# A change to a kernel

A Trainium2 kernel in raw Bass. Each change is traced through the code before it is run; then its result is given, and at the end why.

## The inputs

From the reference program:

~~~python
kernel_name = 'mk_adj_preln_d4_adj_512_2d96b9'
~~~

The reference program's inputs, by name, type and shape:

~~~text
x: float32 [3327, 512]
adj: int32 [3327, 3327]
L0_gnn_W_self: float32 [512, 512]
L0_gnn_b_self: float32 [512]
L0_gnn_W_nb: float32 [512, 512]
L0_gnn_b_nb: float32 [512]
L0_gnn_W_comb: float32 [1024, 512]
L0_gnn_b_comb: float32 [512]
L1_gnn_W: float32 [8, 512, 64]
L1_gnn_a: float32 [8, 128]
L2_gnn_W: float32 [4, 128, 128]
L2_gnn_a: float32 [4, 256]
L3_gnn_W: float32 [512, 512]
L3_gnn_a1: float32 [512]
L3_gnn_a2: float32 [512]
~~~

## The kernel

This version passes the check below. Parts that the changes do not touch are left out, as marked.

~~~python
import concourse.bass as bass
from concourse import mybir
from contextlib import ExitStack
N, D, P = 3327, 512, 128
NT = 26
NEG = -9000000000000000.0
HEADS = [1, 8, 4, 1]
FP32 = mybir.dt.float32
I32 = mybir.dt.int32
ALU = mybir.AluOpType
ACT = mybir.ActivationFunctionType
AX = mybir.AxisListType
class Turns:
    def __init__(self, nc, ctx, name):
        self.sems = {(e, n): ctx.enter_context(nc.semaphore(f"{name}_{e}{n}")) for e in ENGINES for n in (1, 16)}
        self.items = []
        self.last = None
    def turn(self, engine, fn, amount=1):
        item = {"engine": engine, "fn": fn, "amount": amount, "wait": None, "to": None}
        if self.last is not None:
            n = self.last["amount"]
            self.last["to"] = item["wait"] = self.sems[engine, n]
        self.items.append(item)
        self.last = item
    def dma(self, fn):
        self.turn("sync", fn, 16)
    def loop(self, count, body):
        self.turn("sync", None)
        outer, self.items = self.items, []
        start = {"engine": "sync", "fn": None, "amount": 1, "wait": None, "to": None}
        self.items.append(start)
        self.last = start
        body()
        self.turn("sync", None)
        inner, self.items = self.items, outer
        self.items.append({"engine": "loop", "count": count, "items": inner})
        after = {"engine": "sync", "fn": None, "amount": 1, "wait": None, "to": None}
        self.items.append(after)
        self.last = after
    def emit(self, e, name, items=None, i=None):
        for item in self.items if items is None else items:
            if item["engine"] == "loop":
                if any(x["engine"] == name for x in item["items"]):
                    with e.Fori(0, item["count"]) as k:
                        self.emit(e, name, item["items"], k)
                continue
            if item["engine"] != name:
                continue
            if item["wait"] is not None:
                e.wait_ge(item["wait"], 16 if item["wait"] is self.sems[name, 16] else 1)
                e.sem_clear(item["wait"])
            last = item["fn"](e, i) if item["fn"] else None
            if item["to"] is not None:
                if last is None:
                    e.sem_inc(item["to"], 1)
# ... lines 56 to 68 stand in the diff
    def rows(x):
        return x.rearrange("(k p) o -> p k o", p=P)
    def transposed(dst, src):
        for k in range(4):
            def tr(e, i, k=k):
                for c in range(4):
                    last = e.transpose(ps[:, c * P:(c + 1) * P], src[:, c, k * P:(k + 1) * P], ident)
                return last
            T.turn("tensor", tr)
            T.turn("vector", lambda e, i, k=k: e.tensor_copy(dst[:, k, :], ps))
    for which, (w, b, half) in enumerate([("W_nb", "b_nb", 1), ("W_self", "b_self", 0)]):
        T.dma(lambda e, i, w=w: e.dma_start(A, rows(dr[w])))
        T.dma(lambda e, i, half=half: e.dma_start(B, rows(dr["W_comb"][half * D:(half + 1) * D, :])))
        T.dma(lambda e, i, b=b: e.dma_start(g["bcol"], dr[b].rearrange("(k p) -> p k", p=P), allow_slow_non_contiguous=True))
        transposed(C, A)
        for k in range(4):
            def mm(e, i, k=k):
                for c in range(4):
                    last = e.matmul(ps, C[:, c, k * P:(k + 1) * P], B[:, c, :], start=c == 0, stop=c == 3)
# ... lines 88 to 90 left out
        T.dma(lambda e, i, which=which: e.dma_start(dr["PW"][which], A.rearrange("p k o -> p (k o)")))
        def mb(e, i, which=which):
            for c in range(4):
                last = e.matmul(pr[0:1, :], g["bcol"][:, c:c + 1], B[:, c, :],
# ... lines 95 to 97 left out
    T.dma(lambda e, i: e.dma_start(row[0:1, 1, :], dr["b_comb"].rearrange("(a n) -> a n", a=1)))
    T.turn("vector", lambda e, i: e.tensor_tensor(row[0:1, 0, :], pr[0:1, :], row[0:1, 1, :], ALU.add))
    T.dma(lambda e, i: e.dma_start(dr["PB"], row[0:1, 0, :]))
    def scores(l):
        F = D // HEADS[l]
        for s in range(2):
            if l < 3:
                src = dr[f"a{l}"][:, s * F:(s + 1) * F].rearrange("(q h) o -> q h o", q=1)
                dst = row[0:1, 0, :].rearrange("q (h o) -> q h o", o=F)
            else:
                src, dst = dr[f"a3{s}"].rearrange("(q o) -> q o", q=1), row[0:1, 0, :]
            T.dma(lambda e, i, src=src, dst=dst: e.dma_start(dst, src))
            T.turn("tensor", lambda e, i: e.matmul(ps, g["ones"][0:1, :], row[0:1, 0, :], start=True, stop=True))
# ... lines 111 to 117 stand in the diff
        T.dma(lambda e, i, h=h: e.dma_start(A[:, :, h * 64:(h + 1) * 64],
                                            dr["W1"][h].rearrange("(k p) o -> p k o", p=P)))
    scores(1)
    T.dma(lambda e, i: e.dma_start(B[:, :, 0:P], dr["W2"].rearrange("h p o -> p h o")))
    parts = [[(0, 1), (1, -1), (2, -1), (3, -1)], [(1, 1), (0, 1), (3, -1), (2, 1)],
             [(2, 1), (3, 1), (0, 1), (1, -1)], [(3, 1), (2, -1), (1, 1), (0, 1)]]
    for q in range(4):
        for b in range(4):
            c, sign = parts[q][b]
            dst = A[:, b, :].rearrange("p (h q o) -> p h q o", h=4, q=4)[:, :, q, :]
            T.turn("vector", lambda e, i, dst=dst, c=c, sign=sign: e.tensor_scalar(
                dst, B[:, :, c * 32:(c + 1) * 32], float(sign), None, ALU.mult))
    scores(2)
# ... lines 131 to 133 left out
def chain_dense(T, nc, g, dr):
    f = g["f"]
    ident, ps, ps2, ps3 = g["ident"], g["ps"], g["ps2"], g["ps3"]
    WE = g["WE"]
    hT = f(0, 4 * N).rearrange("p (k n) -> p k n", n=N)
    WH = f(13312, 26 * D).rearrange("p (t o) -> p t o", o=D)
    base = 13312 * 2
    DB, U = f(base, N), f(base + 3328, N)
    ADJ = f(base + 6656, N).bitcast(I32)
    V = f(base + 9984, N)
    PT = f(base + 13312, NT * P).rearrange("p (t i) -> p t i", i=P)
# ... lines 145 to 148 left out
    XT, YT, VT, H, HT, BI = (f(b2 + D * k, D) for k in range(6))
    W = f(b2 + 3328, 4 * D).rearrange("p (k o) -> p k o", k=4)
    W2 = f(b2 + 3328 + 4 * D, 4 * D).rearrange("p (k o) -> p k o", k=4)
    st = g["small"]
    WDB = f(x0, 4 * P).rearrange("p (k i) -> p k i", i=P)
# ... lines 154 to 171 left out
    for l in range(4):
        NH, F = HEADS[l], D // HEADS[l]
        T.dma(lambda e, i, l=l: e.dma_start(W.rearrange("p k o -> p (k o)"), dr["PW"][0 if l == 0 else l + 1]))
# ... lines 175 to 179 left out
        def nodes(l=l, NH=NH):
# ... lines 181 to 187 left out
            def tr(e, i):
                for k in range(4):
                    last = e.transpose(ps[:, k * P:(k + 1) * P], H[:, k * P:(k + 1) * P], ident)
# ... lines 191 to 193 left out
            for k in range(4):
                T.dma(lambda e, i, k=k: e.dma_start(dr["HT"][k, :, at(e, i)], HT[:, k * P:(k + 1) * P]))
            def product(w, n, to):
                def mm(e, i):
                    for k in range(4):
                        last = e.matmul(ps[:, 0:n], HT[:, k * P:(k + 1) * P], w(k), start=k == 0, stop=k == 3)
                    return last
                T.turn("tensor", mm)
            product(lambda k: W[:, k, :], D, None)
            T.turn("vector", lambda e, i: e.tensor_copy(YT, ps))
            T.dma(lambda e, i: e.dma_start(dr["WH"][at(e, i), :], YT))
            if l == 0:
                product(lambda k: W2[:, k, :], D, None)
# ... lines 207 to 213 stand in the diff
        for k in range(4):
            T.dma(lambda e, i, k=k: e.dma_start(hT[:, k, :], dr["HT"][k, :, 0:N]))
        T.dma(lambda e, i: e.dma_start(WH[:, 0:NT - 1, :], dr["WH"][0:(NT - 1) * P, :].rearrange("(t p) o -> p t o", p=P)))
        T.dma(lambda e, i: e.dma_start(WH[0:N - (NT - 1) * P, NT - 1, :], dr["WH"][(NT - 1) * P:N, :]))
# ... lines 218 to 224 stand in the diff
                        for k in range(4):
                            last = e.matmul(ps[:, 0:n], WDB[:, k, :], hT[:, k, j:j + n], start=k == 0, stop=k == 3)
                        return last
                    T.turn("tensor", db)
                    T.turn("vector", lambda e, i, j=j, n=n: e.tensor_copy(DB[:, j:j + n], ps[:, 0:n]))
            def rows(l=l, h=h, F=F):
                T.dma(lambda e, i: e.dma_start(ADJ, dr["adj"][at(e, i), :]))
                if l == 0:
                    T.turn("vector", lambda e, i: e.tensor_scalar(U, ADJ, 0.0, None, ALU.is_gt))
                    T.turn("vector", lambda e, i: e.tensor_reduce(st[:, 10:11], U, AX.X, ALU.add))
                    T.turn("vector", lambda e, i: e.tensor_scalar(st[:, 10:11], st[:, 10:11], 1.0, None, ALU.max))
                else:
                    T.dma(lambda e, i: e.dma_start(st[:, 15:16], dr["S"][at(e, i), h:h + 1], allow_slow_non_contiguous=True))
# ... lines 238 to 250 left out
                for c in range(0, NT, 4):
                    js = [(j, min(P, N - j * P)) for j in range(c, min(c + 4, NT))]
                    def tr(e, i, js=js, c=c):
                        for j, n in js:
                            last = e.transpose(ps[0:n, (j - c) * P:(j - c + 1) * P], U[:, j * P:j * P + n], ident)
                        return last
                    T.turn("tensor", tr)
                    full = [j for j, n in js if n == P]
                    T.turn("vector", lambda e, i, c=c, m=len(full): e.tensor_copy(
                        PT[:, c:c + m, :], ps[:, 0:m * P].rearrange("p (t i) -> p t i", i=P)))
                    for j, n in js[len(full):]:
                        T.turn("vector", lambda e, i, j=j, n=n, c=c: e.tensor_copy(
                            PT[0:n, j, :], ps[0:n, (j - c) * P:(j - c + 1) * P]))
                def mm(e, i):
                    for j in range(NT):
                        n = min(P, N - j * P)
                        last = e.matmul(ps2[:, 0:F], PT[0:n, j, :], WH[0:n, j, h * F:(h + 1) * F],
                                        start=j == 0, stop=j == NT - 1)
                    return last
                T.turn("tensor", mm)
                T.turn("vector", lambda e, i: e.tensor_scalar(V[:, 0:F], ps2[:, 0:F], st[:, 12:13], None, ALU.mult))
# ... lines 272 to 277 stand in the diff
def program(nc, ins, out):
    dr = {k: ins[v] for k, v in _W.items()}
    dr.update(x=ins["x"], adj=ins["adj"], out=out)
    with ExitStack() as ctx:
        def scratch(name, shape):
            return nc.dram_tensor(name, shape, FP32, kind="Internal").ap()
        dr["PW"] = scratch("PW", [5, P, 4 * D])
        dr["PB"] = scratch("PB", [1, D])
        dr["XS"] = scratch("XS", [3, N, D])
        dr["Y"] = scratch("Y", [N, D])
        dr["V"] = scratch("V", [N, D])
# ... lines 289 to 297 stand in the diff
        g = {"f": f, "arena_words": words, "ident": misc[:, 0:128], "ones": misc[:, 128:256],
             "WE": misc[:, 256:448].rearrange("p (l k h) -> p l k h", l=3, k=4),
# ... lines 300 to 318 stand in the diff
    import concourse.bacc as _bacc
    from concourse import mybir as _mybir
    from concourse.bass_utils import run_bass_kernel_spmd as _run
    nc = _bacc.Bacc("TRN2", target_bir_lowering=False, num_devices=1)
    arrays, args = {}, {}
    for name in _INS:
        a = _np.ascontiguousarray(inputs[name])
        arrays[f"in_{name}"] = a
        args[name] = nc.dram_tensor(f"in_{name}", a.shape, _mybir.dt.from_np(a.dtype), kind="ExternalInput").ap()
    out = nc.dram_tensor("out_0", (N, D), _mybir.dt.float32, kind="ExternalOutput").ap()
    program(nc, args, out)
    r = _run(nc, [arrays], core_ids=[0])
    return r.results[0]["out_0"]
~~~

## The check

Each version is built for the chip and then run in the instruction-level simulator with its race detector on. The run must end, and the outputs must be finite and agree with the reference within bounds. A version can fail by a data race, a semaphore race, a deadlock, NaN or inf, wrong values, a read of memory that it has not written, or a refusal by the build. The simulator fills memory that was never written with NaN and refuses most reads of bytes that still belong to an earlier tile.

## Change 1, to the kernel above

~~~diff
--- before.py
+++ after.py
@@ -56,13 +56,18 @@
                 else:
                     last.then_inc(item["to"], item["amount"])
 ENGINES = ["sync", "tensor", "vector", "scalar", "gpsimd"]
-def rsqrt_steps(y, var, hv, t):
+def rsqrt_steps(y, var, hv, t, wide=False):
     guess = float(0x5F3759DF - (1 << 30) - (1 << 22))
     yield lambda e: e.tensor_scalar(hv, var, 1e-5, -0.5, ALU.add, ALU.mult)
     yield lambda e: e.tensor_scalar(y.bitcast(I32), hv.bitcast(I32), -0.5, guess, ALU.mult, ALU.add)
     for _ in range(3):
-        yield lambda e: e.tensor_scalar(t, hv, y, y, ALU.mult, ALU.mult)
-        yield lambda e: e.tensor_scalar(y, t, 1.5, y, ALU.add, ALU.mult)
+        if wide:
+            yield lambda e: e.tensor_tensor(t, y, y, ALU.mult)
+            yield lambda e: e.tensor_tensor(t, t, hv, ALU.mult)
+            yield lambda e: e.scalar_tensor_tensor(y, t, 1.5, y, ALU.add, ALU.mult)
+        else:
+            yield lambda e: e.tensor_scalar(t, hv, y, y, ALU.mult, ALU.mult)
+            yield lambda e: e.tensor_scalar(y, t, 1.5, y, ALU.add, ALU.mult)
 def chain_prep(T, nc, g, dr):
     ident, A, B, C, ps = g["ident"], g["wa"], g["wb"], g["wc"], g["ps"]
     WE, row, pr = g["WE"], g["brow"], g["ps2"]
@@ -111,7 +116,7 @@
             for k in range(4):
                 T.turn("vector", lambda e, i, k=k: e.tensor_tensor(C[:, k, :], A[:, k, :], ps, ALU.mult))
             T.turn("vector", lambda e, i, s=s: e.tensor_reduce(
-                WE[:, l - 1, :, s * 8:s * 8 + HEADS[l]],
+                WE[:, l - 1, :, 8 - s * 8:8 - s * 8 + HEADS[l]],
                 C.rearrange("p k (h o) -> p k h o", o=F), AX.X, ALU.add))
         T.dma(lambda e, i: e.dma_start(dr["PW"][l + 1], A.rearrange("p k o -> p (k o)")))
     for h in range(8):
@@ -207,7 +212,7 @@
                 T.turn("vector", lambda e, i: e.tensor_tensor(YT, ps, BI, ALU.add))
                 T.dma(lambda e, i: e.dma_start(dr["V"][at(e, i), :], YT))
             else:
-                product(lambda k: WE[:, l - 1, k, 0:NH], NH, None)
+                product(lambda k: WE[:, l - 1, k, 8:8 + NH], NH, None)
                 T.turn("vector", lambda e, i: e.tensor_copy(st[:, 16:16 + NH], ps[:, 0:NH]))
                 T.dma(lambda e, i: e.dma_start(dr["S"][at(e, i), 0:NH], st[:, 16:16 + NH], allow_slow_non_contiguous=True))
         T.loop(NT, nodes)
@@ -218,7 +223,7 @@
         for h in range(NH):
             if l:
                 T.turn("vector", lambda e, i, l=l, h=h: e.tensor_copy(
-                    WDB, WE[:, l - 1, :, 8 + h:9 + h].broadcast_to([P, 4, P])))
+                    WDB, WE[:, l - 1, :, h:h + 1].broadcast_to([P, 4, P])))
                 for j in range(0, N, D):
                     n = min(D, N - j)
                     def db(e, i, j=j, n=n):
@@ -272,6 +277,596 @@
                 T.dma(lambda e, i: e.dma_start(dr["Y"][at(e, i), h * F:(h + 1) * F], V[:, 0:F]))
             T.loop(NT, rows)
     T.loop(NT, lambda: add_layer(4, dr["out"]))
+BF16 = mybir.dt.bfloat16
+FP16 = mybir.dt.float16
+U8 = mybir.dt.uint8
+U32 = mybir.dt.uint32
+NC = 5
+NK = 16
+SEG = 416
+NSEG = 8
+ROW = 520
+FAR = 4096.0
+class Queues:
+    def __init__(self, nc, ctx):
+        self.nc, self.ctx = nc, ctx
+        self.sem = {e: ctx.enter_context(nc.semaphore(f"q_{e}")) for e in ENGINES[1:]}
+        self.count = dict.fromkeys(self.sem, 0)
+        self.slots = {}
+        self.marks = {}
+        self.items = {e: [] for e in ENGINES}
+    def op(self, engine, fn, key=None):
+        if key is not None:
+            self.count[engine] += 1
+            assert key not in self.marks, key
+            self.marks[key] = (self.sem[engine], self.count[engine])
+        self.items[engine].append((fn, self.sem[engine] if key is not None else None, 1))
+    def dma(self, engine, fn, slot, key):
+        if slot not in self.slots:
+            self.slots[slot] = [self.ctx.enter_context(self.nc.semaphore(f"d_{slot}")), 0]
+        s = self.slots[slot]
+        s[1] += 16
+        self.marks[key] = (s[0], s[1])
+        self.items[engine].append((fn, s[0], 16))
+    def wait(self, engine, *keys):
+        for key in keys:
+            self.items[engine].append((None, key, 0))
+    def emit(self, e, name):
+        met = {}
+        for fn, x, n in self.items[name]:
+            if fn is None:
+                sem, value = self.marks[x]
+                if met.get(id(sem), 0) < value:
+                    met[id(sem)] = value
+                    e.wait_ge(sem, value)
+            else:
+                last = fn(e)
+                if x is not None:
+                    last.then_inc(x, n)
+class Thread:
+    def __init__(self):
+        self.ops = []
+    def __call__(self, fn, *after, key=None, dep=True):
+        self.ops.append((fn, after, key, dep))
+def merged(Q, *threads):
+    threads = [t for t in threads if t.ops]
+    at = sorted(((n + 0.5) / len(t.ops), k, n) for k, t in enumerate(threads) for n in range(len(t.ops)))
+    last = {}
+    for _, k, n in at:
+        fn, after, key, dep = threads[k].ops[n]
+        if dep and n:
+            Q.wait("vector", last[k])
+        Q.wait("vector", *after)
+        last[k] = ("v", Q.count["vector"])
+        Q.op("vector", fn, last[k])
+        if key is not None:
+            Q.marks[key] = Q.marks[last[k]]
+def sparse(Q, nc, g, dr):
+    f, psum = g["f"], g["psum"]
+    ident, WE, SEL = g["ident"], g["WE"], g["sel"]
+    V, S, T, G, SP = "vector", "scalar", "tensor", "gpsimd", "sync"
+    HALF = NSEG * SEG // 2
+    NG = 4
+    at = [0]
+    def take(n, shape=None, dt=None):
+        v = f(at[0], n)
+        at[0] += n
+        if dt is not None:
+            v = v.bitcast(dt)
+        return v if shape is None else v.rearrange(shape[0], **shape[1])
+    X = take(NT * D, ("p (t o) -> p t o", dict(o=D)))
+    Sb = take(NT * 160, ("p (t e) -> p t e", dict(t=NT)), U8)
+    STb = take(NT * 160, ("p (t e) -> p t e", dict(t=NT)), U8)
+    K1 = take(NT * 20, ("p (t c k) -> p t c k", dict(c=NC, k=NK)), U8)
+    WL = [take(4 * D, ("p (k o) -> p k o", dict(k=4))) for _ in range(2)]
+    IDX = take(NT * 6, ("p (t c) -> p t c", dict(c=6)), U32)
+    SM = take(2 * NT * 16, ("p (a t h) -> p a t h", dict(a=2, h=16)))
+    R = take(NT * 18, ("p (t c) -> p t c", dict(c=18)))
+    NEGM = take(NT * NK, ("p (t k) -> p t k", dict(k=NK)))
+    DEG, END, FL, RDEG, HS = take(NT), take(NT), take(NT), take(NT), take(4 * NT, ("p (k t) -> p k t", dict(k=4)))
+    UPPER = take(P)
+    I128, K16, EC, ROWID = take(P), take(NK), take(NC), take(1)
+    hsum, mrow = take(4), take(ROW)
+    small = [take(20) for _ in range(2)]
+    fl = take(4)
+    H = take(D)
+    HT = [take(D, ("p (k i) -> p k i", dict(k=4))) for _ in range(2)]
+    WO = [take(ROW) for _ in range(2)]
+    shared = at[0]
+    ADJ = [take(N + 1) for _ in range(3)]
+    IO = take(HALF // 2, None, FP16)
+    MARK = [take(HALF, None, FP16) for _ in range(2)]
+    CAND, CAND2 = take(64), take(64)
+    VO = take(D)
+    tmp16 = take(NK)
+    kk, colf, z5 = take(NC), take(NC), take(NC)
+    tmp80 = take(NC * NK, ("p (c k) -> p c k", dict(c=NC)))
+    E640, A640, STF = take(640), take(320, None, FP16), take(640)
+    ST6, MV = take(NT * 6, ("p (t c) -> p t c", dict(c=6))), take(NT * 2, ("p (t c) -> p t c", dict(c=2)))
+    RS, NM, HV, TT = take(NT), take(NT), take(NT), take(NT)
+    assert at[0] <= g["arena_words"], at[0]
+    at[0] = shared
+    GB = [take(NC * ROW, ("p (c o) -> p c o", dict(c=NC))) for _ in range(NG)]
+    PG = [take(D) for _ in range(3)]
+    ST32 = take(640)
+    DK = take(NC * NK * 8)
+    EM = take(NK * 8)
+    U5 = take(NC * 8, ("p (c h) -> p c h", dict(c=NC)))
+    P2 = [take(NC * 8, ("p (c h) -> p c h", dict(c=NC))) for _ in range(2)]
+    Y = take(D)
+    VT = [take(D) for _ in range(2)]
+    Y2 = VT[0]
+    rden, u8 = take(8), take(8)
+    assert at[0] <= g["arena_words"], at[0]
+    p_ell, p_q, p_t, p_den, p_small = psum[:, 0, :], psum[:, 1, :], psum[:, 4, :], psum[:, 7, :], psum[:, 7, :]
+    p_num = [psum[:, 2, :], psum[:, 3, :]]
+    p_wh = psum[:, 5:7, :].rearrange("p b o -> p (b o)")
+    def rows(t):
+        return min(P, N - t * P)
+    def parts(t):
+        return [(0, P)] if t < NT - 1 else [(0, 112), (112, rows(t))]
+    def pool(fn, key, *after):
+        if pool.last:
+            Q.wait(G, pool.last)
+        Q.wait(G, *after)
+        Q.op(G, fn, key)
+        pool.last = key
+    pool.last = None
+    def iota(out, pattern, base, mult, key):
+        pool(lambda e: e.iota(out, pattern=pattern, base=base, channel_multiplier=mult,
+                              allow_small_or_imprecise_dtypes=True), key)
+    def pieces(engine, dst, src, t, slot, key):
+        keys = []
+        for q, (a, b) in enumerate(parts(t)):
+            Q.dma(engine, lambda e, a=a, b=b: e.dma_start(dst(a, b), src(a, b)), f"{slot}_{q}", (*key, q))
+            keys.append((*key, q))
+        return keys
+    def done(key, t):
+        return [(*key, q) for q in range(len(parts(t)))]
+    def load_adj(t):
+        if t >= 3:
+            Q.wait(SP, ("mark", t - 3))
+        if t == NT - 1:
+            Q.wait(SP, "adjpad")
+        buf = ADJ[t % 3].bitcast(I32)
+        pieces(SP, lambda a, b: buf[a:b, 0:N], lambda a, b: dr["adj"][t * P + a:t * P + b, :], t, f"adj{t % 3}", ("adj", t))
+    def weights(l, key):
+        slot, which = {0: (0, 0), 10: (1, 1), 1: (0, 2), 2: (1, 3), 3: (0, 4)}[l]
+        Q.dma(SP, lambda e: e.dma_start(WL[slot].rearrange("p k o -> p (k o)"), dr["PW"][which]), f"wl{slot}", key)
+    pool(lambda e: e.memset(X[96:P, NT - 1, :], 0.0), "xpad")
+    for m in range(2):
+        pool(lambda e, m=m: e.memset(MARK[m], 0.0), ("mark0", m))
+    iota(IO, [[1, HALF]], 1, 0, "io")
+    iota(E640, [[1, 640]], 0, 0, "e640")
+    iota(I128, [[1, P]], 1, 0, "i128")
+    iota(K16, [[1, NK]], 0, 0, "k16")
+    iota(EC, [[P, NC]], 0, 1, "ec")
+    iota(ROWID, [[0, 1]], 1, 1, "rowid")
+    pool(lambda e: e.memset(UPPER, 1.0), "upper0")
+    pool(lambda e: e.affine_select(out=UPPER, in_=UPPER, compare_op=ALU.is_gt, fill=0.0, base=0,
+                                   pattern=[[1, P]], channel_multiplier=-1), "upper")
+    pool(lambda e: e.memset(mrow, 0.0), "mrow0")
+    pool(lambda e: e.memset(SM.rearrange("p a t h -> p (a t h)"), 0.0), "sm0")
+    load_adj(0)
+    Q.dma(SP, lambda e: e.dma_start(X[:, 0:13, :], dr["x"][0:13 * P, :].rearrange("(t p) o -> p t o", p=P)), "xa", "xa")
+    load_adj(1)
+    Q.dma(SP, lambda e: e.dma_start(X[:, 13:25, :], dr["x"][13 * P:25 * P, :].rearrange("(t p) o -> p t o", p=P)), "xb", "xb")
+    Q.wait(SP, "xpad")
+    pieces(SP, lambda a, b: X[a:b, NT - 1, :], lambda a, b: dr["x"][(NT - 1) * P + a:(NT - 1) * P + b, :], NT - 1, "xc", ("xc",))
+    load_adj(2)
+    weights(0, ("w", 0))
+    weights(10, ("w", 10))
+    Q.wait(SP, "mrow0")
+    Q.dma(SP, lambda e: e.dma_start(dr["T"][0][N:N + 1, :], mrow[0:1, 0:D]), "zero", "zero")
+    Q.dma(SP, lambda e: e.dma_start(g["brow"][0:1, 0, :], dr["PB"]), "bias", "bias")
+    norm = Thread()
+    for t in range(NT):
+        norm(lambda e, t=t: e.bn_stats(ST6[:, t, :], X[:, t, :]),
+             *(["xa"] if t == 0 else ["xb"] if t == 13 else done(("xc",), t) + ["xpad"] if t == NT - 1 else []), dep=False)
+    for t in range(NT):
+        norm(lambda e, t=t: e.bn_aggr(MV[:, t, :], ST6[:, t, :]), dep=t == 0)
+    for fn in rsqrt_steps(RS, MV[:, :, 1], HV, TT, True):
+        norm(fn)
+    norm(lambda e: e.scalar_tensor_tensor(NM, MV[:, :, 0], -1.0, RS, ALU.mult, ALU.mult), key="ln0")
+    merged(Q, norm)
+    def node_h(t, m, scale, bias, *after):
+        n = rows(t)
+        Q.wait(S, *after)
+        if m:
+            Q.wait(S, ("tr", m - 1))
+        Q.op(S, lambda e: e.activation(H[0:n, :], X[0:n, t, :], ACT.Relu, bias=bias[0:n, :], scale=scale[0:n, :]), ("h", m))
+    def node_tr(t, m):
+        n = rows(t)
+        Q.wait(T, ("h", m))
+        if m:
+            Q.wait(T, ("ht", m - 1))
+        for k in range(4):
+            Q.op(T, lambda e, k=k: e.transpose(p_t[:, k * P:k * P + n], H[0:n, k * P:(k + 1) * P], ident[0:n, 0:n]),
+                 ("tr", m) if k == 3 else None)
+    def node_ht(t, m, sums):
+        n = rows(t)
+        ht = HT[m % 2]
+        Q.wait(S, ("tr", m))
+        if m >= 2:
+            Q.wait(S, ("proj", m - 2))
+        if sums:
+            for k in range(4):
+                Q.op(S, lambda e, k=k: e.activation(ht[:, k, 0:n], p_t[:, k * P:k * P + n], ACT.Copy,
+                                                    accum_out=HS[:, k, t:t + 1]), ("ht", m) if k == 3 else None)
+        else:
+            Q.op(S, lambda e: e.activation(ht[:, :, 0:n], p_t.rearrange("p (k i) -> p k i", k=4)[:, :, 0:n], ACT.Copy),
+                 ("ht", m))
+    def mark(t):
+        Q.wait(S, *done(("adj", t), t), ("mark0", t % 2))
+        if t >= 2:
+            Q.wait(S, ("scan", t - 2))
+        Q.op(S, lambda e: e.activation(MARK[t % 2][:, 0:N], ADJ[t % 3].bitcast(I32)[:, 0:N], ACT.Sign), ("mark", t))
+    def scan(t):
+        v = Thread()
+        mk = MARK[t % 2]
+        v(lambda e: e.tensor_tensor(mk.rearrange("p (a n) -> p a n", a=2), mk.rearrange("p (a n) -> p a n", a=2),
+                                    IO.unsqueeze(1).broadcast_to([P, 2, HALF]), ALU.mult), ("mark", t), "io")
+        for s in range(NSEG):
+            v(lambda e, s=s: e.max(CAND[:, s * 8:s * 8 + 8], mk[:, s * SEG:(s + 1) * SEG]), dep=s == 0,
+              key=("scan", t) if s == NSEG - 1 else None)
+        r = R[:, t, :]
+        v(lambda e: e.tensor_scalar(CAND2[:, 32:64], CAND[:, 32:64], 0.0, float(HALF), ALU.is_gt, ALU.mult))
+        v(lambda e: e.tensor_reduce(FL[:, t:t + 1], CAND.rearrange("p (s k) -> p s k", k=8)[:, :, 7], AX.X, ALU.max), dep=False)
+        v(lambda e: e.tensor_tensor(CAND[:, 32:64], CAND[:, 32:64], CAND2[:, 32:64], ALU.add))
+        v(lambda e: e.max(r[:, 0:8], CAND))
+        v(lambda e: e.match_replace(CAND2, r[:, 0:8], CAND, 0.0))
+        v(lambda e: e.max(r[:, 8:16], CAND2))
+        v(lambda e: e.tensor_scalar(tmp16, r[:, 0:16], 0.0, 0.0, ALU.is_gt, ALU.add, accum_out=DEG[:, t:t + 1]))
+        v(lambda e: e.tensor_scalar(tmp16[:, 0:1], DEG[:, t:t + 1], 0.0, float(N + 1), ALU.is_equal, ALU.mult))
+        v(lambda e: e.tensor_scalar(DEG[:, t:t + 1], DEG[:, t:t + 1], 1.0, None, ALU.max), key=("deg", t))
+        v(lambda e: e.tensor_tensor(r[:, 0:1], r[:, 0:1], tmp16[:, 0:1], ALU.add), dep=False)
+        v(lambda e: e.tensor_copy(r[:, 17:18], ROWID), "rowid", dep=False)
+        v(lambda e: e.tensor_scalar(NEGM[:, t, :], K16, DEG[:, t:t + 1], -1e30, ALU.is_ge, ALU.mult), "k16", dep=False,
+          key=("r", t))
+        return v
+    def off(t):
+        Q.wait(T, ("deg", t), "upper")
+        if t:
+            Q.wait(T, ("end", t - 1))
+        Q.op(T, lambda e: e.matmul(p_small[:, 0:1], UPPER, DEG[:, t:t + 1], start=True, stop=True), ("off", t))
+    def lists(t):
+        v = Thread()
+        r = R[:, t, :]
+        v(lambda e: e.tensor_copy(r[:, 16:17], p_small[:, 0:1]), ("off", t), ("r", t))
+        v(lambda e: e.tensor_tensor(END[:, t:t + 1], DEG[:, t:t + 1], p_small[:, 0:1], ALU.add), key=("end", t), dep=False)
+        v(lambda e: e.tensor_scalar(A640, E640, r[:, 16:17], None, ALU.is_ge), "e640")
+        v(lambda e: e.scalar_tensor_tensor(STF, E640, END[:, t:t + 1], A640, ALU.is_lt, ALU.mult),
+          *([("stb", t - 1), ("edges", t - 1)] if t else []), key=("stf", t))
+        pe = p_q[:, 0:NC * 18].rearrange("p (c k) -> p c k", k=18)
+        v(lambda e: e.tensor_tensor(kk, EC, pe[:, :, 16], ALU.subtract), ("edges", t), "ec")
+        v(lambda e: e.tensor_tensor(K1[:, t, :, :], K16.unsqueeze(1).broadcast_to([P, NC, NK]),
+                                    kk.unsqueeze(2).broadcast_to([P, NC, NK]), ALU.is_equal))
+        v(lambda e: e.tensor_tensor(Sb[:, t, :].rearrange("p (c i) -> p c i", c=NC), I128.unsqueeze(1).broadcast_to([P, NC, P]),
+                                    pe[:, :, 17:18].broadcast_to([P, NC, P]), ALU.is_equal), "i128", dep=False)
+        v(lambda e: e.tensor_tensor(tmp80, K1[:, t, :, :], pe[:, :, 0:NK], ALU.mult), key=("sb", t))
+        v(lambda e: e.tensor_reduce(colf, tmp80, AX.X, ALU.add))
+        v(lambda e: e.tensor_scalar(z5, colf, 0.0, FAR, ALU.is_equal, ALU.mult))
+        v(lambda e: e.scalar_tensor_tensor(IDX[:, t, 0:NC], colf, -1.0, z5, ALU.add, ALU.add), key=("idx", t))
+        return v
+    def edges(t):
+        Q.wait(T, ("stf", t))
+        if t:
+            Q.wait(T, ("sb", t - 1))
+        for c in range(NC):
+            Q.op(T, lambda e, c=c: e.matmul(p_q[:, c * 18:(c + 1) * 18], STF[:, c * P:(c + 1) * P], R[:, t, :], start=True, stop=True),
+                 ("edges", t) if c == NC - 1 else None)
+    def stb(t):
+        Q.wait(S, ("stf", t))
+        Q.op(S, lambda e: e.activation(STb[:, t, :], STF, ACT.Copy), ("stb", t))
+    def own(t, which):
+        n = rows(t)
+        key = ("pa", "pb")[which]
+        Q.wait(T, ("ht", t), ("w", 10 * which), "bias")
+        if t:
+            Q.wait(T, (("wo", "vo")[which], t - 1))
+        dst = p_num[which]
+        for k in range(4):
+            last = k == 3 and which == 0
+            Q.op(T, lambda e, k=k, last=last: e.matmul(dst[0:n, :], HT[t % 2][:, k, 0:n], WL[which][:, k, :], start=k == 0,
+                                                       stop=last), (key, t) if last else None)
+        if which:
+            Q.op(T, lambda e: e.matmul(dst[0:n, :], g["ones"][0:1, 0:n], g["brow"][0:1, 0, :], start=False, stop=True), (key, t))
+            Q.marks["proj", t] = Q.marks[key, t]
+    def own_out(t, which):
+        n = rows(t)
+        buf = VO if which else WO[0]
+        dst = p_num[which]
+        name = ("tout", "vout")[which]
+        Q.wait(S, (("pa", "pb")[which], t))
+        if t:
+            Q.wait(S, *done((name, 0, t - 1), t - 1))
+        Q.op(S, lambda e: e.activation(buf[0:n, 0:D], dst[0:n, :], ACT.Copy), (("wo", "vo")[which], t))
+        Q.wait(SP, (("wo", "vo")[which], t))
+        to = dr["V"] if which else dr["T"][0]
+        pieces(SP, lambda a, b: to[t * P + a:t * P + b, :], lambda a, b: buf[a:b, 0:D], t, name, (name, 0, t))
+    mark(0)
+    for t in range(NT + 1):
+        if t < NT:
+            if t == 0:
+                node_h(0, 0, RS[:, 0:1], NM[:, 0:1], "ln0")
+                node_tr(0, 0)
+                node_ht(0, 0, False)
+            if t + 1 < NT:
+                mark(t + 1)
+                if t + 1 == NT - 4:
+                    pool(lambda e: e.memset(ADJ[(NT - 1) % 3][96:P, :], 0.0), "adjpad", ("mark", NT - 4))
+                node_h(t + 1, t + 1, RS[:, t + 1:t + 2], NM[:, t + 1:t + 2], "ln0")
+            own(t, 0)
+        if t:
+            edges(t - 1)
+        if t < NT:
+            if t + 1 < NT:
+                node_tr(t + 1, t + 1)
+            own(t, 1)
+            off(t)
+        merged(Q, *([scan(t)] if t < NT else []), *([lists(t - 1)] if t else []))
+        if t:
+            stb(t - 1)
+        if t < NT:
+            if t + 3 < NT:
+                load_adj(t + 3)
+            if t + 1 < NT:
+                node_ht(t + 1, t + 1, False)
+            own_out(t, 0)
+            own_out(t, 1)
+    end = Thread()
+    end(lambda e: e.tensor_reduce(fl[:, 0:1], FL, AX.X, ALU.max), ("idx", NT - 1))
+    end(lambda e: e.tensor_reduce(fl[:, 1:2], R[:, :, 15], AX.X, ALU.max), dep=False)
+    end(lambda e: e.tensor_reduce(fl[:, 2:3], END, AX.X, ALU.max), dep=False)
+    end(lambda e: e.reciprocal(RDEG, DEG), dep=False)
+    end(lambda e: e.tensor_scalar(fl[:, 2:3], fl[:, 2:3], float(NC * P), None, ALU.is_gt))
+    end(lambda e: e.tensor_reduce(fl[:, 3:4], fl[:, 0:3], AX.X, ALU.max), key="fl")
+    Q.wait(T, "fl", ("end", NT - 1))
+    Q.op(T, lambda e: e.matmul(p_small[:, 0:1], g["ones"], fl[:, 3:4], start=True, stop=True), "flag0")
+    end(lambda e: e.tensor_scalar(g["flag"], p_small[:, 0:1], 0.5, None, ALU.is_gt), "flag0", key="flag")
+    merged(Q, end)
+    for s in range(NG):
+        pool(lambda e, s=s: e.memset(GB[s].rearrange("p c o -> p (c o)"), 0.0), ("g0", s), "flag", ("stb", NT - 1),
+             ("vo", NT - 1), *done(("vout", 0, NT - 1), NT - 1))
+    pool(lambda e: e.memset(VT[(NT - 1) % 2][96:P, :], 0.0), "vpad")
+    def layer(l):
+        NH, F = HEADS[l], D // HEADS[l]
+        width = ROW if l else D
+        par = l % 2
+        if l < 3:
+            Q.wait(SP, ("mean", l - 1) if l >= 1 else ("proj", NT - 1), ("proj", NT - 1))
+            weights(l + 1, ("w", l + 1))
+        def gather(t):
+            i, s = l * NT + t, t % NG
+            if t == 0:
+                Q.wait(G, *[k for u in range(NT) for k in done(("tout", l, u), u)], ("meanout", l) if l else "zero",
+                       *[("g0", u) for u in range(NG)], ("idx", NT - 1))
+            if t >= NG:
+                Q.wait(G, ("pg", i - NG))
+            elif l:
+                Q.wait(G, *[("pg", l * NT - u) for u in range(1, NG + 1)])
+            for c in range(NC):
+                Q.dma(G, lambda e, c=c: e.indirect_dma_start(
+                    GB[s][:, c, 0:width], None, dr["T"][l],
+                    bass.IndirectOffsetOnAxis(ap=IDX[:, t, c:c + 1], axis=0), bounds_check=N, oob_is_err=False),
+                    f"g{s}{c}", ("g", i, c))
+        def sel(t):
+            i = l * NT + t
+            if i >= 3:
+                Q.wait(S, ("num", i - 3))
+            Q.op(S, lambda e: e.activation(SEL[:, i % 3, :], Sb[:, t, :], ACT.Copy), ("sel", i))
+        def st32(t):
+            i = l * NT + t
+            if i == NT:
+                Q.wait(S, ("g0", 0))
+            if i > NT:
+                Q.wait(S, ("sme", i - 1))
+            Q.op(S, lambda e: e.activation(ST32, STb[:, t, :], ACT.Copy), ("st32", i))
+        def scores(t):
+            v = Thread()
+            i, s = l * NT + t, t % NG
+            d = GB[s][:, :, D:D + NH]
+            dk = DK[:, 0:NC * NK * NH].rearrange("p (c k h) -> p c k h", c=NC, k=NK)
+            v(lambda e: e.tensor_tensor(dk, K1[:, t, :, :].unsqueeze(3).broadcast_to([P, NC, NK, NH]),
+                                        d.unsqueeze(2).broadcast_to([P, NC, NK, NH]), ALU.mult),
+              *[("g", i, c) for c in range(NC)], *([("ell", i - 1)] if i > NT else []), key=("dk", i))
+            em = EM[:, 0:NK * NH].rearrange("p (k h) -> p k h", k=NK)
+            v(lambda e: e.tensor_tensor(em, p_ell[:, 0:NK * NH].rearrange("p (k h) -> p k h", k=NK),
+                                        NEGM[:, t, :].unsqueeze(2).broadcast_to([P, NK, NH]), ALU.add), ("ell", i), key=("em", i))
+            v(lambda e: e.tensor_reduce(u8[:, 0:NH], EM[:, 0:NK * NH].rearrange("p (k h) -> p h k", k=NK), AX.X, ALU.max))
+            sm = SM[:, par, t, :]
+            v(lambda e: e.tensor_tensor(u8[:, 0:NH], u8[:, 0:NH], sm[:, 0:NH], ALU.add), ("sm", l, t), "sm0")
+            v(lambda e: e.scalar_tensor_tensor(sm[:, 8:8 + NH], u8[:, 0:NH], 0.2, u8[:, 0:NH], ALU.mult, ALU.max), key=("m8", i))
+            pq = p_q[:, 0:NC * 16].rearrange("p (c h) -> p c h", h=16)
+            v(lambda e: e.tensor_tensor(U5[:, :, 0:NH], d, pq[:, :, 0:NH], ALU.add), ("sme", i),
+              *([("exp", i - 1)] if i > NT else []))
+            v(lambda e: e.scalar_tensor_tensor(U5[:, :, 0:NH], U5[:, :, 0:NH], 0.2, U5[:, :, 0:NH], ALU.mult, ALU.max))
+            v(lambda e: e.tensor_tensor(U5[:, :, 0:NH], U5[:, :, 0:NH], pq[:, :, 8:8 + NH], ALU.subtract), key=("u5", i))
+            return v
+        def ell(t):
+            i = l * NT + t
+            Q.wait(T, ("dk", i), ("sel", i), *([("em", i - 1)] if i > NT else []))
+            for c in range(NC):
+                Q.op(T, lambda e, c=c: e.matmul(p_ell[:, 0:NK * NH], SEL[:, i % 3, c * P:(c + 1) * P],
+                                                DK[:, c * NK * NH:(c + 1) * NK * NH],
+                                                start=c == 0, stop=c == NC - 1), ("ell", i) if c == NC - 1 else None)
+        def to_edges(t):
+            i = l * NT + t
+            Q.wait(T, ("m8", i), ("st32", i), *([("u5", i - 1)] if i > NT else []))
+            for c in range(NC):
+                Q.op(T, lambda e, c=c: e.matmul(p_q[:, c * 16:(c + 1) * 16], ST32[:, c * P:(c + 1) * P], SM[:, par, t, :],
+                                                start=True, stop=True), ("sme", i) if c == NC - 1 else None)
+        def exp(t):
+            i = l * NT + t
+            Q.wait(S, ("u5", i), *([("num", i - 2)] if i >= NT + 2 else []))
+            Q.op(S, lambda e: e.activation(P2[i % 2][:, :, 0:NH], U5[:, :, 0:NH], ACT.Exp), ("exp", i))
+        def weigh(t):
+            v = Thread()
+            i, s = l * NT + t, t % NG
+            p5 = P2[i % 2]
+            v(lambda e: e.tensor_scalar(p5[:, :, 0:NH], p5[:, :, 0:NH], 1.0, None, ALU.min), ("exp", i), key=("p", i))
+            for c in range(NC):
+                j = i * NC + c
+                v(lambda e, c=c, j=j: e.tensor_tensor(
+                    PG[j % 3].rearrange("p (h o) -> p h o", h=NH), GB[s][:, c, 0:D].rearrange("p (h o) -> p h o", h=NH),
+                    p5[:, c, 0:NH].unsqueeze(2).broadcast_to([P, NH, F]), ALU.mult),
+                    *([("used", j - 3)] if j - 3 >= NT * NC else []), key=("pgc", j), dep=c == 0)
+            return v
+        def sums(t, c0, c1):
+            i, s = l * NT + t, t % NG
+            num = p_num[i % 2]
+            if c0 == 0:
+                Q.wait(T, ("sel", i), *([("y", i - 2)] if i >= 2 else []))
+            for c in range(c0, c1):
+                j = i * NC + c
+                Q.wait(T, ("pgc", j) if l else ("g", i, c))
+                rhs = PG[j % 3] if l else GB[s][:, c, 0:D]
+                Q.op(T, lambda e, c=c, rhs=rhs: e.matmul(num, SEL[:, i % 3, c * P:(c + 1) * P], rhs, start=c == 0, stop=c == NC - 1),
+                     ("used", j))
+            if c1 < NC:
+                return
+            if l:
+                Q.wait(T, ("p", i), *([("rden", i - 1)] if i > NT else []))
+                for c in range(NC):
+                    Q.op(T, lambda e, c=c: e.matmul(p_den[:, 0:NH], SEL[:, i % 3, c * P:(c + 1) * P], P2[i % 2][:, c, 0:NH],
+                                                    start=c == 0, stop=c == NC - 1), ("num", i) if c == NC - 1 else None)
+            else:
+                Q.marks["num", i] = Q.marks["pg", i] = Q.marks["used", i * NC + NC - 1]
+        def finish(t):
+            v = Thread()
+            i = l * NT + t
+            num = p_num[i % 2]
+            x = X[:, t, :]
+            if l == 0:
+                v(lambda e: e.scalar_tensor_tensor(Y, num, RDEG[:, t:t + 1], VT[t % 2], ALU.mult, ALU.add),
+                  ("num", i), *done(("vin", t), t), key=("y", i))
+                v(lambda e: e.scalar_tensor_tensor(x, Y, 0.0, x, ALU.max, ALU.add))
+            else:
+                v(lambda e: e.tensor_scalar(rden[:, 0:NH], p_den[:, 0:NH], 1e-30, None, ALU.max), ("num", i), key=("rden", i))
+                v(lambda e: e.reciprocal(rden[:, 0:NH], rden[:, 0:NH]))
+                if l == 3:
+                    out = VT[t % 2]
+                    v(lambda e: e.scalar_tensor_tensor(out, num, rden[:, 0:1], x, ALU.mult, ALU.add),
+                      *(done(("out", t - 2), t - 2) if t >= 2 else []), key=("y", i))
+                    return v
+                v(lambda e: e.tensor_tensor(Y.rearrange("p (h o) -> p h o", h=NH), num.rearrange("p (h o) -> p h o", h=NH),
+                                            rden[:, 0:NH].unsqueeze(2).broadcast_to([P, NH, F]), ALU.mult), key=("y", i))
+                if l == 2:
+                    v(lambda e: e.tensor_scalar(Y2, Y, 0.0, None, ALU.min), key=("mn", i))
+                    v(lambda e: e.scalar_tensor_tensor(Y, Y, 0.0, x, ALU.max, ALU.add))
+                    v(lambda e: e.scalar_tensor_tensor(x, Y2, -1.0, Y, ALU.add, ALU.add), ("elu", i))
+                else:
+                    v(lambda e: e.tensor_tensor(x, x, Y, ALU.add))
+            m = i + NT
+            st = small[m % 2]
+            v(lambda e: e.bn_stats(st[:, 0:6], x))
+            v(lambda e: e.bn_aggr(st[:, 6:8], st[:, 0:6]))
+            for k, fn in enumerate(rsqrt_steps(st[:, 8:9], st[:, 7:8], st[:, 13:14], st[:, 14:15], False)):
+                v(fn, *([("h", m - 2)] if k == 1 else []))
+            v(lambda e: e.scalar_tensor_tensor(st[:, 9:10], st[:, 6:7], -1.0, st[:, 8:9], ALU.mult, ALU.mult), key=("ln", m))
+            return v
+        def finish_out(t):
+            i = l * NT + t
+            if l == 2:
+                Q.wait(S, ("mn", i))
+                Q.op(S, lambda e: e.activation(Y2, Y2, ACT.Exp), ("elu", i))
+            if l == 3:
+                out = VT[t % 2]
+                Q.wait(SP, ("y", i))
+                pieces(SP, lambda a, b: dr["out"][t * P + a:t * P + b, :], lambda a, b: out[a:b, :], t, f"out{t % 2}", ("out", t))
+                return
+            m = i + NT
+            node_h(t, m, small[m % 2][:, 8:9], small[m % 2][:, 9:10], ("ln", m))
+        def products(t):
+            n = rows(t)
+            m = (l + 1) * NT + t
+            w, ht = WL[l % 2], HT[m % 2]
+            Q.wait(T, ("ht", m), ("w", l + 1), ("wo", m - 1))
+            for k in range(4):
+                Q.op(T, lambda e, k=k: e.matmul(p_wh[0:n, 0:D], ht[:, k, 0:n], w[:, k, :], start=k == 0, stop=k == 3))
+            for k in range(4):
+                Q.op(T, lambda e, k=k: e.matmul(p_wh[0:n, D:D + 16], ht[:, k, 0:n], WE[:, l, k, :], start=k == 0, stop=k == 3),
+                     ("proj", m) if k == 3 else None)
+        def products_out(t):
+            n = rows(t)
+            m = (l + 1) * NT + t
+            buf = WO[t % 2]
+            Q.wait(S, ("proj", m))
+            if t >= 2:
+                Q.wait(S, *done(("tout", l + 1, t - 2), t - 2))
+            else:
+                Q.wait(S, *[k for u in (NT - 2, NT - 1) for k in done(("tout", l, u), u)])
+            Q.op(S, lambda e: e.activation(buf[0:n, :], p_wh[0:n, 0:ROW], ACT.Copy), ("wo1", m))
+            Q.op(S, lambda e: e.activation(SM[0:n, (l + 1) % 2, t, 0:8], p_wh[0:n, ROW:ROW + 8], ACT.Copy), ("wo", m))
+            Q.marks["sm", l + 1, t] = Q.marks["wo", m]
+            Q.wait(SP, ("wo1", m))
+            pieces(SP, lambda a, b: dr["T"][l + 1][t * P + a:t * P + b, :], lambda a, b: buf[a:b, :], t, f"to{t % 2}", ("tout", l + 1, t))
+        def load_v(t):
+            if t >= 2:
+                Q.wait(SP, ("y", t - 2))
+            else:
+                Q.wait(SP, "vpad", *[k for u in range(NT) for k in done(("vout", 0, u), u)])
+            pieces(SP, lambda a, b: VT[t % 2][a:b, :], lambda a, b: dr["V"][t * P + a:t * P + b, :], t, f"v{t % 2}", ("vin", t))
+        more = l < 3
+        ahead = 2
+        for t in range(ahead):
+            gather(t)
+        sel(0)
+        if l:
+            st32(0)
+        if l == 0:
+            load_v(0)
+        for r in range(NT + 4):
+            on = lambda d: 0 <= r - d < NT
+            if more and on(3):
+                node_tr(r - 3, (l + 1) * NT + r - 3)
+            if l and on(0):
+                ell(r)
+            if on(1):
+                sums(r - 1, 0, 2)
+            if l and on(0):
+                to_edges(r)
+            if more and on(3):
+                products(r - 3)
+            if on(1):
+                sums(r - 1, 2, NC)
+            merged(Q, *([scores(r)] if l and on(0) else []), *([weigh(r - 1)] if l and on(1) else []),
+                   *([finish(r - 2)] if on(2) else []))
+            if l and on(1):
+                Q.marks["pg", l * NT + r - 1] = Q.marks["pgc", (l * NT + r - 1) * NC + NC - 1]
+            if r + 1 < NT:
+                sel(r + 1)
+            if more and on(3):
+                node_ht(r - 3, (l + 1) * NT + r - 3, True)
+                products_out(r - 3)
+            if l and on(0):
+                exp(r)
+                if r + 1 < NT:
+                    st32(r + 1)
+            if on(2):
+                finish_out(r - 2)
+            if l == 0 and r + 1 < NT:
+                load_v(r + 1)
+            if r + ahead < NT:
+                gather(r + ahead)
+        if more:
+            m = (l + 1) * NT + NT - 1
+            v = Thread()
+            v(lambda e: e.tensor_reduce(hsum, HS, AX.X, ALU.add), ("ht", m))
+            v(lambda e: e.tensor_scalar(hsum, hsum, 1.0 / N, None, ALU.mult), key=("hsum", l))
+            merged(Q, v)
+            Q.wait(T, ("hsum", l))
+            for k in range(4):
+                Q.op(T, lambda e, k=k: e.matmul(p_t[0:1, :], hsum[:, k:k + 1], WL[l % 2][:, k, :], start=k == 0, stop=k == 3),
+                     ("mean", l) if k == 3 else None)
+            Q.wait(S, ("mean", l), *([("meanout", l)] if l else ["zero"]))
+            Q.op(S, lambda e: e.activation(mrow[0:1, 0:D], p_t[0:1, :], ACT.Copy), ("mrow", l))
+            Q.wait(T, ("mrow", l))
+            Q.wait(SP, ("mrow", l))
+            Q.dma(SP, lambda e: e.dma_start(dr["T"][l + 1][N:N + 1, :], mrow[0:1, :]), "meanout", ("meanout", l + 1))
+    for l in range(4):
+        layer(l)
+    Q.wait(SP, *[k for t in (NT - 2, NT - 1) for k in done(("out", t), t)])
 _W = {"W_self": "L0_gnn_W_self", "b_self": "L0_gnn_b_self", "W_nb": "L0_gnn_W_nb", "b_nb": "L0_gnn_b_nb",
       "W_comb": "L0_gnn_W_comb", "b_comb": "L0_gnn_b_comb", "W1": "L1_gnn_W", "a1": "L1_gnn_a",
       "W2": "L2_gnn_W", "a2": "L2_gnn_a", "W3": "L3_gnn_W", "a30": "L3_gnn_a1", "a31": "L3_gnn_a2"}
@@ -289,9 +884,12 @@
         dr["WH"] = scratch("WH", [N, D])
         dr["HT"] = scratch("HT", [4, P, N])
         dr["S"] = scratch("S", [N, 8])
-        words = 44000
+        dr["T"] = [scratch(f"T{l}", [N + 1, ROW if l else D]) for l in range(4)]
+        words = 49700
         arena = ctx.enter_context(nc.sbuf_tensor("arena", [P, words], FP32))
-        misc = ctx.enter_context(nc.sbuf_tensor("misc", [P, 1024 + 3 * 64 + 512], FP32))
+        misc = ctx.enter_context(nc.sbuf_tensor("misc", [P, 1536], FP32))
+        sel = ctx.enter_context(nc.sbuf_tensor("sel", [P, 3, 640], FP32))
+        flag = ctx.enter_context(nc.sbuf_tensor("flag", [P, 1], I32))
         psum = ctx.enter_context(nc.psum_tensor("psum", [P, 8, D], FP32))
         def f(o, n):
             return arena[:, o:o + n]
@@ -300,19 +898,31 @@
              "bcol": misc[:, 448:452], "small": misc[:, 460:500],
              "brow": misc[:, 512:1536].rearrange("p (a n) -> p a n", a=2),
              "wa": f(0, 2048).rearrange("p (k o) -> p k o", k=4), "wb": f(2048, 2048).rearrange("p (k o) -> p k o", k=4),
-             "wc": f(4096, 2048).rearrange("p (k o) -> p k o", k=4),
+             "wc": f(4096, 2048).rearrange("p (k o) -> p k o", k=4), "flag": flag[:, :], "psum": psum, "sel": sel,
              "ps": psum[:, 0, :], "ps2": psum[:, 1, :], "ps3": psum[:, 2, :]}
-        T = Turns(nc, ctx, "turn")
+        def run(name, emit):
+            with nc.Block(name) as block:
+                for engine, on in zip(ENGINES, (block.sync, block.tensor, block.vector, block.scalar, block.gpsimd)):
+                    on(lambda e, engine=engine: emit(e, engine))
+        T = Turns(nc, ctx, "prep")
         T.turn("gpsimd", lambda e, i: e.memset(g["ident"], 0.0))
         T.turn("gpsimd", lambda e, i: e.memset(g["ones"], 1.0))
+        T.turn("gpsimd", lambda e, i: e.memset(misc[:, 256:448], 0.0))
         T.turn("gpsimd", lambda e, i: e.affine_select(out=g["ident"], in_=g["ident"], compare_op=ALU.not_equal,
                                                       fill=1.0, base=0, pattern=[[-1, P]], channel_multiplier=1))
         chain_prep(T, nc, g, dr)
-        chain_dense(T, nc, g, dr)
-        block = ctx.enter_context(nc.Block())
-        for name in ENGINES:
-            {"sync": block.sync, "tensor": block.tensor, "vector": block.vector, "scalar": block.scalar, "gpsimd": block.gpsimd}[name](
-                lambda e, name=name: T.emit(e, name))
+        T.turn("sync", None)
+        run("prep", T.emit)
+        Q = Queues(nc, ctx)
+        sparse(Q, nc, g, dr)
+        run("edges", Q.emit)
+        Dn = Turns(nc, ctx, "dense")
+        chain_dense(Dn, nc, g, dr)
+        def fallback(e, name):
+            full = e.value_load(g["flag"][0:1, 0:1], min_val=0, max_val=1)
+            with e.If(full.eq(1)):
+                Dn.emit(e, name)
+        run("dense", fallback)
 _INS = ["x", "adj", *_W.values()]
 def kernel(**inputs):
     import numpy as _np
~~~

### Trace

1. Hunks in order.
 - `rsqrt_steps` gains a `wide` form.
 - `scores` writes the a-halves of WE swapped, and both dense readers of WE follow.
 - `Queues`, `Thread`, `merged` and `sparse` are new: arena tiles, PSUM banks 0-7, one counting semaphore per compute engine, and DMA slot semaphores.
 - `program` gains T0..T3, a 49700-word arena, `sel`, `flag`, the zeroing of WE, and three blocks, the last of them a guarded dense fallback.

2. WE swap. The first half goes to columns 8.., the second to 0... The dense code reads `8:8 + NH` for S and `h:h + 1` for WDB, which matches the old meaning. WE is `misc[:, 256:448]`, zeroed before `chain_prep`, so 16-column products read written bytes. Closed.

3. Space in bytes. Arena 49700*4 = 198800, misc 6144, sel 7680, flag 4: total 212628. The Trainium skill gives about 208 KiB usable per partition, or about 212,800. It fits by about 200 bytes. Inside the arena, `shared` is 13312+4160+4160+520+4096+156+832+468+416+208+128+150+524+40+4+512+1024+1040 = 31750. The first phase ends at 48557 words and the second at 46766, both under 49700.

4. Do the second-phase tiles overwrite live first-phase ones? GB memsets wait on "flag", `("stb", NT - 1)`, `("vo", NT - 1)` and the last vout. `load_v(0)` waits on "vpad" and every vout. Gathers wait on every "g0". Closed by those waits.

5. First phase, PSUM. `off(t)` waits on `("end", t - 1)`, the last reader of bank 7. `edges(t)` waits on `("sb", t - 1)`, marked on `tmp80`, the last reader of bank 1. `own` waits on wo/vo of t-1 for banks 2 and 3. `node_tr` waits on `("ht", m - 1)` for bank 4. Ordered.

6. Same-engine reads on VectorE. In `scan` the ops from 17 on are DEG max (key "deg"), r add (`dep=False`), ROWID copy (`dep=False`), and NEGM with `DEG[:, t:t + 1]` as a scalar and `dep=False`. NEGM waits only on "k16", a gpsimd count. At t=0 no other thread is merged in, so no semaphore orders DEG's write before NEGM's read. The Trainium skill says VectorE's drain is not a visibility fence, and also that one intervening op removed the staleness it measured; here two intervene. Whether the detector reports this is not settled by the printed lines. It stays open as a possible race.

7. Last tile: 127 rows. X[96:P] and ADJ slot 1 [96:P] are zeroed before the loads ("xpad", "adjpad"). Pad row 127 has degree 0, so it gets column N+1, index N. Unused edge slots get index 4095, above `bounds_check=N`, and keep the zeroed or older finite GB contents. Finite.

8. Gather slots: within a layer `g{s}{c}` is reissued only after `("pg", i - NG)`, which follows a consumer that waited on the earlier count; the first four gathers of layers 1 to 3 wait on the last four `pg` marks of the layer before. Weights: WL[0] takes w0, w1, w3 and WL[1] takes w10, w2, each after the preceding proj or mean. No two increments can meet one wait.

9. Queue order in layer 1, round r, where each queue follows emission order. TensorE: node_tr(r-3), ell(r), sums c=0,1, to_edges(r), products(r-3), sums c=2..4. VectorE order from `merged` is (n+0.5)/len. Scores has 8 ops: dk .06, em .19, max .31, add .44, m8 .56, u5 chain .69, .81, .94. Weigh has 6: p .08, pgc .25, .42, .58, .75, .92. Does the u5 chain's wait on sme(r) hang? to_edges sits behind sums c=0,1, which need pgc at .25 and .42, both earlier than .69. pgc3 at .75 needs used c=0, also before to_edges. Layer 1 moves.

10. Layer 2 adds a ScalarE round trip inside `finish`: `v(lambda e: e.tensor_scalar(Y2, Y, 0.0, None, ALU.min), key=("mn", i))`, then `scalar_tensor_tensor(x, Y2, -1.0, Y, ...)`, with `("elu", i)` as its wait. Only `finish_out` makes ("elu", i), on ScalarE. Is that reached while VectorE waits in the middle of its merged list?

11. Count `finish` for l=2: rden, reciprocal, Y, mn, Y update, x, bn_stats, bn_aggr, 8 rsqrt steps, NM: 17 ops. x has n=5, so its place is 5.5/17 = .32. Round r=2 merges scores(2), weigh(1), finish(0). Ahead of x on VectorE are dk, p, em, pgc0, the max at .3125 and finish's first five. Behind it are m8 at .56 and the u5 chain ending at .94.

12. ScalarE emission in round 2: sel(3), nothing for on(3), then `if l and on(0): exp(r)`, then st32(3), then `if on(2): finish_out(r - 2)`. exp(2) begins with `Q.wait(S, ("u5", i), ...)` with i = 54. The "u5" key is on the subtract, the last scores op at .94. So the elu activation for i=52 lies behind exp(54) on ScalarE, exp(54) needs VectorE's .94 op, and VectorE is held at .32 by ("elu", 52). The wait is emitted on VectorE's queue, so later vector ops cannot pass it.

13. Could the wait be skipped? `emit` drops a wait only if that engine has already waited for at least that value on the same semaphore. VectorE's earlier ScalarE waits are exp(53) and lower counts, issued before elu(52), so the value is new. The skill describes the ScalarE and VectorE queues as strict FIFO. The cycle is real on every schedule: elu(52) after exp(54) after u5(54) after x(52) after elu(52).

14. Middle rounds r=3..25 would have it too. There `products_out(r - 3)` also stands ahead of finish_out and needs to_edges, hence m8 at .56. Only r=26 and 27, without scores, are free of it. Layer 3 has no elu.

15. Remaining places: the fallback block is never reached. Block `prep` ends with a sync turn after its last DMA. No further fault is needed.

16. Weighing: the layer-2 cycle is certain and independent of data. The unsynchronised DEG read comes earlier in time, but two ops intervene and its report depends on the detector's model. The forecast is a hang in layer 2, round 2, with a data race as the alternative.

Verdict before the run: it deadlocks (chance of passing: 3 in 100).

### Result

The version failed with a data race.

~~~text
RaceCondition: Single-core race (core 0)
READ(arena) without proper synchronization with prior op WRITE(arena) which is DVE instruction #149, but this READ is only synchronized with DVE instructions through #148.
Prior Instruction I-5293 : DVE TensorScalarPtr wait:S[q_vector]>=81 out=[dt.float32@arena_set+28120:[[49700, 128], [1, 1]]] in=[dt.float32@arena_set+28120:[[49700, 128], [1, 1]], 1] op0=AluOpType.max reverse0=False op1=AluOpType.bypass reverse1=False apply_transpose=False is_tensor_scalar_addr=False is_scalar_tensor_tensor=False is_tensor_tensor_scan=False negate_second_output=False  update:S[q_vector]++1
Current Instruction I-5297 : DVE TensorScalarPtr out=[dt.float32@arena_set+27704:[[49700, 128], [1, 16]]] in=[dt.float32@arena_set+28584:[[49700, 128], [1, 16]], dt.float32@arena_set+28120:[[49700, 128], [1, 1]], -1000000000000000000000000000000] op0=AluOpType.is_ge reverse0=False op1=AluOpType.mult reverse1=False apply_transpose=False is_tensor_scalar_addr=False is_scalar_tensor_tensor=False is_tensor_tensor_scan=False negate_second_output=False  update:S[q_vector]++1
~~~

## Trying a fix

Step 6 found the race: write #149 is the `DEG` maximum at arena+28120, and the `NEGM` read is synchronised only through #148. `NEGM` must wait on `("deg", t)`. Step 12's cycle lies behind it, so layer 2's exponential must precede `exp(r)` on ScalarE.

~~~diff
--- before.py
+++ after.py
@@ -522,5 +522,5 @@
         v(lambda e: e.tensor_tensor(r[:, 0:1], r[:, 0:1], tmp16[:, 0:1], ALU.add), dep=False)
         v(lambda e: e.tensor_copy(r[:, 17:18], ROWID), "rowid", dep=False)
-        v(lambda e: e.tensor_scalar(NEGM[:, t, :], K16, DEG[:, t:t + 1], -1e30, ALU.is_ge, ALU.mult), "k16", dep=False,
+        v(lambda e: e.tensor_scalar(NEGM[:, t, :], K16, DEG[:, t:t + 1], -1e30, ALU.is_ge, ALU.mult), "k16", ("deg", t), dep=False,
           key=("r", t))
         return v
@@ -766,9 +766,10 @@
             v(lambda e: e.scalar_tensor_tensor(st[:, 9:10], st[:, 6:7], -1.0, st[:, 8:9], ALU.mult, ALU.mult), key=("ln", m))
             return v
+        def elu(t):
+            i = l * NT + t
+            Q.wait(S, ("mn", i))
+            Q.op(S, lambda e: e.activation(Y2, Y2, ACT.Exp), ("elu", i))
         def finish_out(t):
             i = l * NT + t
-            if l == 2:
-                Q.wait(S, ("mn", i))
-                Q.op(S, lambda e: e.activation(Y2, Y2, ACT.Exp), ("elu", i))
             if l == 3:
                 out = VT[t % 2]
@@ -835,4 +836,6 @@
             if l and on(1):
                 Q.marks["pg", l * NT + r - 1] = Q.marks["pgc", (l * NT + r - 1) * NC + NC - 1]
+            if l == 2 and on(2):
+                elu(r - 2)
             if r + 1 < NT:
                 sel(r + 1)
~~~

The added wait counts the `DEG` write itself, and VectorE issued that write earlier. The other printed `dep=False` reads are covered by waits already made. The moved exponential needs only `("mn", i)`, and ScalarE work ahead of it belongs to earlier rounds, so the cycle opens. No tile or semaphore is added. The remaining risk is a fault in the later layers or in the values, which the first run never reached. Chance of passing: 77 in 100.

The patched version passed the check.

The pass confirms that both faults are gone together; no run tested either hunk alone, and the patched version was not run on a chip. The patch cures them. "must wait on `("deg", t)`" is too strong: at t=0 a wait for Vector count 82, 83 or 84 serves `NEGM`, so its default wait would also serve. Placing `elu(r - 2)` first gives up the chance for `sel(r + 1)` and `node_ht` to run before `("mn", i)` is reached.

## Why change 1 failed

Under the race check, a Vector read of what an earlier Vector instruction wrote needs an explicit drain between them or a wait that orders it after the writer: one that counts the writer or a later Vector op, or one on another engine's work that itself waited for the writer. The rule comes from the message, and the Trainium skill's Vector page supports it: the drain after every op does not make a same-engine read-after-write safe. The dense kernel before the change linked its instructions with a wait at each turn.

The hidden fault has its own rule. ScalarE takes its queue in order, so the Exp that Vector waits for in the middle of a merged round may not stand behind work that needs a later Vector op of that round.

Harm of the race on a chip is unclear: the skill measured stale scalars between consecutive ops and says one intervening op removed that, and here two intervene.

The trace in hindsight. Step 6 found the exact pair and its `dep=False`, then said that whether it is reported "is not settled by the printed lines". Step 16 ranked it below the hang because "two ops intervene". That took a measurement of silicon for the race check's rule. The `norm` thread raises `q_vector` to 64, so the `DEG` max, the eighteenth of 21 ops in `scan(0)`, waits for 81 and raises the count to 82. At t=0 no wait on VectorE up to and including those of `NEGM` reaches 82, long before layer 2.

Step 6 did not say why later tiles escape. From t=1 the merged `IDX` op (place .955) waits on `z5` (.864), issued after the `DEG` max (.833), so `NEGM` (.976) is covered.

The cycle of steps 10 to 13 recounts correctly. Step 14 was wrong to call r=26 free of a cycle: there `products_out(23)`, ahead of `finish_out(24)` on ScalarE, needs `products(23)`, which on TensorE lies behind the c=1 matmul of `sums(25, 0, 2)`. That matmul needs the second pgc op of `weigh(25)` at .42, behind the x op at .32 that waits for elu. So the Exp has to stand ahead of `products_out` as well as `exp(r)`, and the patched version puts it ahead of both. The hang itself never showed in a run, since the race stopped the first version and the patch removed both faults at once.

To carry over. Where a same-engine dependency flag is turned off on one op, compare the highest count that engine has already waited for with the count of each operand's writer, and look for a wait on another engine that was itself ordered after that writer, especially on the first trip, when no merged thread supplies a later wait. Do not let intervening instructions stand in for that wait under the race check.
